# A change to a kernel

A Trainium2 kernel in raw Bass. Each change is traced through the code before it is run; then its result is given, and at the end why.

## The kernel

This version passes the check below. Parts that the changes do not touch are left out, as marked.

~~~python
from contextlib import ExitStack
import concourse.bass as bass
from concourse import mybir
F32 = mybir.dt.float32
BF16 = mybir.dt.bfloat16
F16 = mybir.dt.float16
I32 = mybir.dt.int32
U32 = mybir.dt.uint32
U16 = mybir.dt.uint16
ALU = mybir.AluOpType
ACT = mybir.ActivationFunctionType
AX = mybir.AxisListType
P = 128
# ... lines 14 to 16 left out
ARENA = 52900
SMALL = 3420
class Handoff:
    def __init__(self, ready, freed, slots, first=0):
        self.ready, self.freed, self.slots, self.first = ready, freed, slots, first
    def after(self, jobs):
        assert jobs % 2 == 0
# ... lines 24 to 37 left out
class Chain:
# ... lines 39 to 44 left out
    def wait(self, but=0):
        if self.n > but:
            self.eng.wait_ge(self.sem, self.n - but)
def gps_layer(nc, x, src, dst, norm_g, norm_b, W1, a_src1, a_dst1, b1, W2, a_src2, a_dst2, b2, Wu, bu,
              w_qkv, w_proj, b_proj, router_w, w_gate, w_up, w_down, ws_gate, ws_up, ws_down, sg_w, sg_b,
              out, upto=99, dbg=None):
    N, D = x.shape
    KD = D // P
    NT = 10
    T = N // NT
    E = src.shape[0]
    EC = E // T
    H1, C1 = a_src1.shape
    H2, C2 = a_src2.shape
    NH = 12
    DG = 3
    G = -(-N // DG)
    NBK = NT * DG
    CW = DG * G
    NCH = (E + NBK * (P - 1)) // P
    NCH += NCH % 2
    SRS = 512
# ... lines 67 to 69 left out
    assert T * NT == N and T * EC == E and T <= P and G <= 512 and NTM % 2 == 1
    NG = [(i * G, min(G, N - i * G)) for i in range(DG)]
    with ExitStack() as ctx:
        def sem(name):
            return ctx.enter_context(nc.semaphore(name))
        arena = ctx.enter_context(nc.sbuf_tensor("arena", [P, ARENA], F32))
        ps = [ctx.enter_context(nc.psum_tensor(f"bank{i}", [P, 512], F32)) for i in range(8)]
        def words(off, n, dt=F32):
            v = arena[:, off:off + n]
            return v if dt == F32 else v.bitcast(dt)
        small_at = [0]
        def small(n, dt=F32):
            w = n if dt in (F32, I32, U32) else (n + 1) // 2
            v = words(small_at[0], w, dt)
            small_at[0] += w
            assert small_at[0] <= SMALL, small_at
# ... lines 86 to 90 left out
        iota_i = small(G, I32)
        route1 = small_at[0]
        ones_b = small(P, BF16)
        tri = small(P, BF16)
        triinc = small(P, BF16)
        later = small(EC, BF16)
        iota = small(G)
        iota_h = small(G + 1, F16)
# ... lines 99 to 116 left out
        slot_i = small(EC, I32)
        edge_v = small(EC, I32)
        bucket_row = small(NCH)
        offs_i = small(NCH, I32)
        junk8 = small(8)
        A0 = SMALL
        B0 = A0 + NT * D
        F0 = B0 + NT * D
        C0 = F0 + 4 * 193 * NT
# ... lines 126 to 128 left out
        assert G0 + 6700 <= ARENA
# ... lines 130 to 134 left out
        edge_table = scratch("edge_table", [P * NCH, 1], I32)
# ... lines 136 to 138 left out
        s_const = sem("const_ready")
        s_iota = sem("iota_step")
        s_edges = sem("edges_in")
        s_gb = sem("gain_bias_in")
        s_x = [sem(f"x_in{g}") for g in range(5)]
        s_avec = sem("avec_in")
        s_w1 = sem("w1_in")
        s_stats = sem("ln_stats")
        s_std = sem("ln_std")
        s_xn = sem("xn_ready")
        s_oh = sem("edge_onehot")
        s_tot = sem("edge_totals")
        s_br = sem("edge_base_ready")
        s_cnt = sem("bucket_counts")
        s_chunks = sem("bucket_chunks")
        s_starts = sem("bucket_starts")
        s_startrow = sem("start_row")
        s_cmp = sem("chunk_cmp")
        s_bk = sem("chunk_bucket")
        s_rank = sem("rank_ready")
        s_rankfree = sem("rank_taken")
        s_slot = sem("slots_ready")
        s_inval = sem("table_invalid")
        s_invmem = sem("invalid_words")
        s_scat = sem("edges_scattered")
        s_tabin = sem("table_in")
        s_wa = sem("wa_ready")
        s_h1ones = sem("h1_ones")
        s_dve = sem("dve_step")
        s_act = sem("act_step")
        s_pool = sem("pool_step")
        s_dbg = sem("dbg")
        s_offs = sem("chunk_offsets")
        s_fin_taken = sem("gnn_taken")
        s_zero = sem("slots_zeroed")
        XT = Handoff(sem("banks_filled"), [sem("banks_taken_act"), sem("banks_taken_dve")], 4)
        HH = XT.after(4 * NT)
        xs = words(A0, NT * D).rearrange("p (t d) -> p t d", t=NT)
        xm = words(B0, NT * D).rearrange("p (t d) -> p t d", t=NT)
        avec = words(B0, 2 * D)
        xnT = words(C0, KD * N).rearrange("p (k n) -> p k n", k=KD)
        xmT = words(D0, KD * N).rearrange("p (k n) -> p k n", k=KD)
        w1x = words(E0, 776 * KD).rearrange("p (k h n) -> p k h n", k=KD, h=2)
        h1 = words(F0, 772 * NT).rearrange("p (t h c) -> p t h c", t=NT, h=H1)
        ttr_junk = words(F0, 4 * C1).rearrange("p (b c) -> p b c", b=4)
        g = G0
        onehot = words(g, EC * NBK // 2, BF16).rearrange("p (c b) -> p c b", c=EC)
        g += EC * NBK // 2
        base0 = words(g, EC * NBK // 2, BF16).rearrange("p (c b) -> p c b", c=EC)
        g += EC * NBK // 2
        EC1 = EC - P
        base1 = words(g, EC1 * NBK // 2, BF16).rearrange("p (c b) -> p c b", c=EC1)
        g += EC1 * NBK // 2
        ef = words(g, 6 * EC).rearrange("p (i c) -> p i c", i=6)
        src_i, dst_i, src_f, dst_f, st_f, dg_f = [ef[:, i, :] for i in range(6)]
        g += 6 * EC
        tot0 = words(g, NBK // 2, BF16)
        g += NBK // 2
        tot1 = words(g, NBK // 2, BF16)
        g += NBK // 2
        chb = words(g, 4)
        g += 4
        startrow = words(g, NBK // 2, BF16)
        g += NBK // 2
# ... lines 203 to 211 stand in the diff
        m = A0 + 2 * D * KD
        kbuf = words(m, 2 * D).rearrange("p (b n) -> p b n", b=2)
        m += 2 * D
        vbuf = words(m, 2 * KD * 129).rearrange("p (b k n) -> p b k n", b=2, k=KD)
        m += 2 * KD * 129
        ohs = words(m, 4 * 64, BF16).rearrange("p (b n) -> p b n", b=4)
        m += 4 * 64
        ohd = words(m, 4 * 210, BF16).rearrange("p (b n) -> p b n", b=4)
        m += 4 * 210
        vtab = words(m, NCH, I32)
        m += NCH
        vtmp = words(m, NCH, I32)
        m += NCH
        srow = words(m, NCH)
# ... lines 226 to 232 stand in the diff
        counts_flat = words(A0, CW16, U16)[:, 0:NT * CW]
        counts = counts_flat.rearrange("p (t n) -> p t n", t=NT)
        m = A0 + CW16
        wout = [words(w, 384 * 2 * KD).rearrange("p (k n) -> p k n", k=2 * KD) for w in (m, E0)]
        m += 384 * 2 * KD
        mrow = words(m, 2 * 384).rearrange("p (b n) -> p b n", b=2)
        m += 2 * 384
        assert m <= A0 + 2 * D * KD + 2 * D + 2 * KD * 129
        m = G0
        qbuf = words(m, 2 * G).rearrange("p (b n) -> p b n", b=2)
        m += 2 * G
        ebuf = words(m, 2 * G).rearrange("p (b n) -> p b n", b=2)
        m += 2 * G
        rbuf = words(m, 2 * G).rearrange("p (b n) -> p b n", b=2)
        m += 2 * G
        dbuf = words(m, G)
        m += G
# ... lines 250 to 255 left out
        assert m <= ARENA, m
# ... lines 257 to 281 left out
        out1 = [words(m + h * NT * C1, NT * C1).rearrange("p (t c) -> p t c", t=NT) for h in range(H1)]
        m += H1 * NT * C1
        assert m <= F0
# ... lines 285 to 306 left out
        assert m <= ARENA - D, m
        out1T = words(lat0, KD * N).rearrange("p (k n) -> p k n", k=KD)
        assert KD * N <= 9 * N
        h2 = words(F0, NT * H2 * (C2 + 1)).rearrange("p (t h c) -> p t h c", t=NT, h=H2)
        m = F0 + NT * H2 * (C2 + 1)
# ... lines 312 to 315 left out
        assert m <= C0
        x2 = words(A0, NT * D).rearrange("p (t d) -> p t d", t=NT)
        wub = words(B0, H2 * D).rearrange("p (h n) -> p h n", h=H2)
# ... lines 319 to 347 left out
        for first, H in ((0, H1), (H1, H2)):
# ... lines 349 to 358 left out
        xf = words(B0, NT * D).rearrange("p (t d) -> p t d", t=NT)
        xfT = words(F0, KD * N).rearrange("p (k n) -> p k n", k=KD)
        wsgu = words(F0 + KD * N, KD * 2 * HS).rearrange("p (k n) -> p k n", k=KD)
        m = F0 + KD * N + KD * 2 * HS
# ... lines 363 to 373 left out
        assert m <= 36004, m
# ... lines 375 to 379 left out
        WB = [ARENA - 3 * KD * D, B0]
        assert m <= WB[0], (m, WB)
# ... lines 382 to 393 left out
        assert m <= 36004, m
        NGB = 6
        gath = words(B0, NGB * D).rearrange("p (b n) -> p b n", b=NGB)
        route_at = [route0]
        def route(n, dt=F32):
            w = n if dt in (F32, I32, U32) else (n + 1) // 2
            v = words(route_at[0], w, dt)
            route_at[0] += w
            assert route_at[0] <= route1, (route_at, route1)
# ... lines 403 to 421 left out
        sloti = route(2 * NT, I32).rearrange("p (k t) -> p k t", k=2)
        slt_tmp = route(2 * NT * NE).rearrange("p (k t e) -> p k t e", k=2, t=NT)
        ecnt_i = route(2, I32)
# ... lines 425 to 429 left out
        etile_i = route(NTM, I32)
        eused_i = route(NE, I32)
        s_dummy = None
        block = ctx.enter_context(nc.Block())
        tp, dv, sc, pl = nc.tensor, nc.vector, nc.scalar, nc.gpsimd
# ... lines 435 to 439 left out
        if upto == 1:
            HH.wait_all_taken(type("L", (), {"wait_ge": lambda self, s, v: dbg_waits.append((s, v))})(), 2 * NT)
            dbg_waits += [(s_slot, 1), (s_scat, 16 * EC), (s_offs, 1), (s_zero, 16 * NTM)]
            dbg_outs += [("d_h1", h1[0:T]), ("d_s1", s1[0:T]), ("d_v", edge_v[0:T]), ("d_offs", offs_i[0:1]), ("d_xnT", xnT)]
        if upto == 2:
            dbg_waits += [(s_mixout[0], 320), (s_mixout[1], 320), (s_scat, 16 * EC), (s_zero, 16 * NTM)]
            dbg_outs += [("d_mix", mixed_dram)]
        if upto == 3:
            dbg_waits += [(s_hout, NT * H1), (s_zero, 16 * NTM)]
# ... lines 449 to 508 left out
        def ffn_sync(sp):
            sp.wait_ge(s_hout, NT * (H1 + H2))
# ... lines 511 to 535 left out
        def ffn_pool(pool):
# ... lines 537 to 539 left out
            def expert_ready(e):
                for i in range(3):
# ... lines 542 to 544 left out
                    pl.memset(junk8[0:1, 4 + i:5 + i], 0.0).then_inc(s_ewready[i], 1)
# ... lines 546 to 573 left out
        def ffn_pe(pe):
# ... lines 575 to 622 left out
            for t in range(NT):
                ins = tp.matmul(ps[6][0:NE, 0:1], picked[0:T, t, :], ones_b[0:T, 0:1], start=(t == 0), stop=(t == NT - 1))
            ins.then_inc(s_cnt, 1)
            shared_up(1)
            pe.wait_ge(s_chunks, 2)
            tp.matmul(ps[6][0:1, 8:8 + NE], ech_b[0:NE, 0:1], tri[0:NE, 0:NE], start=True, stop=True)
            tp.matmul(ps[6][0:NE, 16:17], triinc[0:NE, 0:NE], ech_b[0:NE, 0:1], start=True, stop=True).then_inc(s_starts, 1)
            pe.wait_ge(s_startrow, 2)
            o = ps[5][0:T, 0:NT * NE].rearrange("p (t e) -> p t e", t=NT)
            tp.matmul(o, tri[0:T, 0:T], picked[0:T], start=True, stop=False)
            for t in range(NT - 1):
                n = NT - 1 - t
                tp.matmul(o[:, t + 1:NT], ones_b[0:T, 0:T], picked[0:T, t:t + 1].to_broadcast([T, n, NE]),
                          start=False, stop=False)
            tp.matmul(o, ones_b[0:1, 0:T], estart[0:1, 0:NE].unsqueeze(1).to_broadcast([1, NT, NE]),
                      start=False, stop=True).then_inc(s_epre, 1)
            pe.wait_ge(s_cmp, 2)
            tp.matmul(ps[7][0:1, 0:NTM], ones_b[0:NE, 0:1], ecmp[0:NE, 0:NTM], start=True, stop=True).then_inc(s_bk, 1)
# ... lines 641 to 750 left out
        def ffn_dve(dve, step, norm_stats):
            stt = dv.scalar_tensor_tensor
# ... lines 753 to 757 left out
            for t in range(NT):
                dv.tensor_scalar(xf[0:T, t], x2[0:T, t], mv[0:T, t, 0:1], rstd[0:T, t:t + 1], ALU.subtract, ALU.mult)\
# ... lines 760 to 777 left out
            for k in range(2):
                step(dv.tensor_tensor(oh[0:T, k], iota[0:T, 0:NE].unsqueeze(1).to_broadcast([T, NT, NE]),
                                      ixf[0:T, k].unsqueeze(2).to_broadcast([T, NT, NE]), ALU.is_equal))
            step.wait()
            dv.tensor_tensor(picked[0:T], oh[0:T, 0], oh[0:T, 1], ALU.add).then_inc(s_picked, 1)
            m0 = mx8[0:T, :, 0:1]
            step(dv.tensor_tensor(ex[0:T], lg[0:T, :, 0:NE], m0.to_broadcast([T, NT, NE]), ALU.subtract))
            dv.tensor_tensor(ex2[0:T], mx8[0:T, :, 0:2], m0.to_broadcast([T, NT, 2]), ALU.subtract).then_inc(s_exin, 1)
            dve.wait_ge(s_cnt, 2)
            step(dv.tensor_scalar(ecnt_i[0:NE, 0:1], ps[6][0:NE, 0:1], float(P - 1), None, ALU.add))
            step.wait()
            step(dv.tensor_scalar(ecnt_i[0:NE, 1:2], ecnt_i[0:NE, 0:1], 7, None, ALU.arith_shift_right))
            step.wait()
            dv.tensor_copy(ech_b[0:NE, 0:1], ecnt_i[0:NE, 1:2]).then_inc(s_chunks, 1)
            dve.wait_ge(s_starts, 2)
            dv.tensor_scalar(estart[0:1], ps[6][0:1, 8:8 + NE], float(P), None, ALU.mult).then_inc(s_startrow, 1)
            step(dv.tensor_copy(eend[0:NE], ps[6][0:NE, 16:17]))
            step.wait()
            dv.tensor_scalar(ecmp[0:NE, 0:NTM], iota[0:NE, 0:NTM], eend[0:NE], None, ALU.is_ge).then_inc(s_cmp, 1)
            dve.wait_ge(s_epre, 1)
            slots = ps[5][0:T, 0:NT * NE].rearrange("p (t e) -> p t e", t=NT)
            for k in range(2):
                step(dv.tensor_tensor(slt_tmp[0:T, k], slots, oh[0:T, k], ALU.mult))
            step.wait()
            step(dv.tensor_reduce(slotf[0:T], slt_tmp[0:T], AX.X, ALU.add))
            step.wait()
            dv.tensor_copy(sloti[0:T], slotf[0:T]).then_inc(s_sloti, 1)
            dve.wait_ge(s_bk, 2)
            step(dv.tensor_scalar(eused_i[0:1], ps[6][0:1, 8:8 + NE], 1.0, None, ALU.add))
            step.wait()
            dv.tensor_scalar(etile_i[0:1], ps[7][0:1, 0:NTM], float(NE - 1), None, ALU.min).then_inc(s_et, 1)
            dve.wait_ge(s_exout, 2)
            step(dv.tensor_reduce(esum[0:T], ex[0:T], AX.X, ALU.add))
# ... lines 811 to 813 left out
            step(dv.tensor_tensor(pk[0:T], ex2[0:T], erec[0:T].unsqueeze(2).to_broadcast([T, NT, 2]), ALU.mult))
            step.wait()
            step(dv.tensor_reduce(psum2[0:T], pk[0:T], AX.X, ALU.add))
            step.wait()
            step(dv.reciprocal(prec[0:T], psum2[0:T]))
            step(dv.tensor_scalar(oma[0:T], alpha[0:T], -1.0, 1.0, ALU.mult, ALU.add))
            step.wait()
            step(dv.tensor_tensor(prec[0:T], prec[0:T], oma[0:T], ALU.mult))
            step.wait()
            step(dv.tensor_tensor(gate[0:T], pk[0:T], prec[0:T].unsqueeze(2).to_broadcast([T, NT, 2]), ALU.mult))
            def shared_h(t):
# ... lines 825 to 828 left out
                dv.tensor_tensor(sg_h[0:T, t % 2], ps[2 * (t % 2) + 1][0:T, 0:HS], sg_s[0:T, t % 2], ALU.mult).then_inc(s_sh, 1)
            def shared_out(t):
                for hf in range(2):
                    dve.wait_ge(s_sdn, 2 * t + hf + 1)
                    cols = x2[0:T, t, hf * 384:(hf + 1) * 384]
                    stt(out=cols, in0=ps[6 + hf][0:T, 0:384], scalar=alpha[0:T, t:t + 1], in1=cols,
                        op0=ALU.mult, op1=ALU.add).then_inc(s_sout, 1)
# ... lines 836 to 842 left out
            def tile(j, b):
                for i in range(2):
                    dve.wait_ge(s_silu, 2 * j + 1 + i)
                    dve.wait_ge(s_up, 2 * j + 1 + i)
                    dv.tensor_tensor(hh[:, b, i * 384:(i + 1) * 384], ps[2 + i][:, 0:384], gs[:, b, i * 384:(i + 1) * 384],
                                     ALU.mult).then_inc(s_h, 1)
# ... lines 849 to 858 left out
            for q in range(2 * NT):
# ... lines 860 to 863 left out
                stt(out=x2[0:T, t], in0=gath[0:T, q % NGB], scalar=gate[0:T, t, k:k + 1], in1=x2[0:T, t],
                    op0=ALU.mult, op1=ALU.add).then_inc(s_comb, 1)
# ... lines 866 to 874 left out
        def _(sp):
            sp.dma_start(src_i.bitcast(I32)[0:T], src.rearrange("(p c) -> p c", p=T)).then_inc(s_edges, 16)
            sp.dma_start(dst_i.bitcast(I32)[0:T], dst.rearrange("(p c) -> p c", p=T)).then_inc(s_edges, 16)
            for g in range(5):
                rows_dma(sp, xs[0:T, 2 * g:2 * g + 2], x_rows[:, 2 * g:2 * g + 2], s_x[g])
            sp.dma_start(avec[:, 0:D], a_src1.rearrange("h c -> (h c)").partition_broadcast(P)).then_inc(s_avec, 16)
            sp.dma_start(avec[:, D:2 * D], a_dst1.rearrange("h c -> (h c)").partition_broadcast(P)).then_inc(s_avec, 16)
            for hf in range(2):
                sp.dma_start(w1x[:, :, hf, 0:384], W1[:, hf * 384:(hf + 1) * 384].rearrange("(k p) n -> p k n", p=P)).then_inc(s_w1, 16)
# ... lines 884 to 890 left out
            sp.wait_ge(s_slot, 1)
            sp.wait_ge(s_bk, 1)
            sp.dma_start(biasb, bu.partition_broadcast(P)).then_inc(s_bias, 16)
            sp.dma_start(bias2, b_proj.partition_broadcast(P)).then_inc(s_bias, 16)
            sp.wait_ge(s_scat, 16 * EC)
# ... lines 896 to 904 left out
            sp.wait_ge(s_den, KD * DG)
            load_wout(1)
            sp.wait_ge(s_mixT, KD * DG)
# ... lines 908 to 925 left out
            sp.wait_ge(s_ptused, NT * (H1 + H2))
            sp.wait_ge(s_t, NT * (H1 + H2))
            sp.wait_ge(s_e, NT * (H1 + H2))
# ... lines 929 to 938 left out
        def _(pool):
            step = Chain(pool, s_pool)
            step(pl.memset(ident, 0.0))
            pl.memset(ones, 1.0).then_inc(s_const, 1)
            pl.memset(zeros, 0.0).then_inc(s_const, 1)
            pl.memset(ones_b, 1.0).then_inc(s_const, 1)
            pl.memset(epst, EPS).then_inc(s_const, 1)
            step(pl.memset(tri, 1.0))
            step(pl.memset(triinc, 1.0))
            step(pl.memset(later, 1.0))
            step(pl.iota(iota_i, pattern=[[1, G]], base=0, channel_multiplier=0))
            step.wait()
            pl.affine_select(out=ident, in_=ident, compare_op=ALU.not_equal, fill=1.0, base=0,
                             pattern=[[-1, P]], channel_multiplier=1).then_inc(s_const, 1)
            pl.affine_select(out=tri, in_=tri, compare_op=ALU.is_ge, fill=0.0, base=-1,
                             pattern=[[1, P]], channel_multiplier=-1).then_inc(s_const, 1)
            pl.affine_select(out=triinc, in_=triinc, compare_op=ALU.is_ge, fill=0.0, base=0,
                             pattern=[[1, P]], channel_multiplier=-1).then_inc(s_const, 1)
            pl.affine_select(out=later, in_=later, compare_op=ALU.is_ge, fill=0.0, base=-1,
                             pattern=[[1, EC]], channel_multiplier=-1).then_inc(s_const, 1)
            pl.tensor_copy(iota, iota_i).then_inc(s_const, 1)
            pl.tensor_copy(iota_h[:, 0:G], iota_i).then_inc(s_const, 1)
            pl.memset(invalid, P * SRS).then_inc(s_invmem, 1)
            pool.wait_ge(s_invmem, 1)
            pl.dma_start(edge_table.rearrange("(p c) a -> p (c a)", p=P), invalid).then_inc(s_inval, 16)
            pool.wait_ge(s_inval, 16)
            pool.wait_ge(s_slot, 1)
            for c in range(EC):
                pl.indirect_dma_start(edge_table[:, :], bass.IndirectOffsetOnAxis(ap=slot_i[0:T, c:c + 1], axis=0),
                                      edge_v[0:T, c:c + 1], None).then_inc(s_scat, 16)
            if upto < 6:
                return
            ffn_pool(pool)
        @block.tensor
        def _(pe):
            def transposes(which, srct):
                for t in range(NT):
                    pe.wait_ge(s_xn, which * NT + t + 1)
                    for hf in range(2):
                        q = (which * NT + t) * 2 + hf
                        XT.wait_free(pe, q)
                        for i in range(3):
                            k = 3 * hf + i
# ... lines 982 to 1003 stand in the diff
                cs = slice(RC * j, RC * j + RC)
                tp.matmul(o, tri[0:T, 0:T], onehot[0:T, cs, :], start=True, stop=False)
                tp.matmul(o, ones_b[:, 0:T], base0[:, cs, :], start=False, stop=False)
                if RC * j >= P:
                    c1 = slice(RC * j - P, RC * j - P + RC)
# ... lines 1009 to 1018 stand in the diff
            for t in range(NT):
                for hf in range(2):
                    q = 2 * t + hf
                    HH.wait_free(pe, q)
                    for k in range(KD):
# ... lines 1024 to 1029 stand in the diff
            pe.wait_ge(s_wkv, 16)
            def kv_accumulate(t):
                pe.wait_ge(s_kfeat, 2 * t + 2)
                pe.wait_ge(s_vsb, 2 * t + 2)
                for pr in range(KD):
                    ins = tp.matmul(ps[4 + pr // 3][:, (pr % 3) * 129:(pr % 3) * 129 + 129],
                                    kbuf[0:T, t % 2, pr * P:(pr + 1) * P], vbuf[0:T, t % 2, pr, :],
                                    start=(t == 0 and pr % 3 == 0), stop=(t == NT - 1 and pr % 3 == 2),
                                    skip_group_check=True)
                ins.then_inc(s_kvused, 1)
            for t in range(NT):
                for hf in range(2):
# ... lines 1042 to 1058 left out
            steps = [(mb, i) for mb in range(KD) for i in range(DG)]
# ... lines 1060 to 1067 left out
            def chunk_products(i):
                for j in range(2 * i, min(2 * i + 2, NCH)):
# ... lines 1070 to 1072 left out
                    tp.matmul(ps[4 + j % 2][0:T, 0:G], ohs[:, j % 4, 0:T], ohd[:, j % 4, 0:G],
# ... lines 1074 to 1111 left out
            assert 2 * pair >= NCH
# ... lines 1113 to 1115 left out
            pe.wait_ge(s_acc, NCH)
# ... lines 1117 to 1126 left out
            def row_to_banks(r):
                pe.wait_ge(s_diag, r + 1)
                for i in range(DG):
# ... lines 1130 to 1151 left out
            heads(1, H1, C1, h1, 0)
            if upto < 4:
                return
            pe.wait_ge(s_hout, NT * H1)
            for t in range(NT):
                for hf in range(2):
# ... lines 1158 to 1160 left out
                    for i in range(3):
                        c = c0 + i * P
                        if c // C1 == (c + P - 1) // C1:
                            ins = tp.transpose(ps[q % 4][:, i * T:(i + 1) * T],
                                               out1[c // C1][0:T, t, c % C1:c % C1 + P], ident[0:T, 0:T])
                        else:
                            a, n = c // C1, C1 - c % C1
                            tp.matmul(ps[q % 4][0:n, i * T:(i + 1) * T], out1[a][0:T, t, c % C1:C1], ident[0:T, 0:T],
# ... lines 1169 to 1182 left out
            heads(2, H2, C2, h2, H1)
            if upto < 5:
                return
            pe.wait_ge(s_hout, NT * (H1 + H2))
# ... lines 1187 to 1206 left out
        def _(act):
# ... lines 1208 to 1224 left out
            act.wait_ge(s_const, 10)
# ... lines 1226 to 1234 left out
            def take_h1(q):
                t = q // 2
                HH.wait_filled(act, q)
                sc.activation(h1[0:T, t, 0:2, 0:C1], ps[q % 4][0:T, 0:384].rearrange("p (h c) -> p h c", h=2), ACT.Copy)
                HH.taken(sc.activation(s1[0:T, t, 0].rearrange("p s a -> p (s a)"), ps[q % 4][0:T, 384:388], ACT.Copy), q)
            act.wait_ge(s_inval, 16)
            for t in range(NT):
                take_h1(2 * t)
# ... lines 1243 to 1251 left out
            for s in range(KD * DG):
                n = NG[s % DG][1]
# ... lines 1254 to 1263 left out
            for st in range(NT):
                if st >= 2:
                    act.wait_ge(s_mskT, st - 1)
                elif st == 0:
                    act.wait_ge(s_mixrow, 2 * NT)
                    act.wait_ge(s_acc, NCH)
                sc.activation(tbuf[0:T, st % 2], counts[0:T, st, 0:N], ACT.Copy).then_inc(s_cf, 1)
            def copy_row(kind, n):
                r = row_no(kind, n)
                for i in range(DG):
# ... lines 1274 to 1298 left out
            heads(H1, 0)
# ... lines 1300 to 1312 left out
            heads(H2, H1)
            if upto < 5:
                return
            for t in range(0, NT, 2):
                O2.wait_filled(act, t)
                act.wait_ge(s_b2, 16)
                for h in range(H2):
                    ins = sc.activation(out2T[0:C2, h, t * T:(t + 1) * T], ps[t % 4][0:C2, h * T:(h + 1) * T],
                                        ACT.Identity, bias=b2col[0:C2, h:h + 1])
                O2.taken(ins, t)
            if upto < 6:
                return
            ffn_act(act)
        @block.vector
# ... lines 1327 to 1406 stand in the diff
                        dve.wait_ge(waits[t // 2], 32)
                    for i in range(2):
                        ins = dv.bn_stats(stats[0:T, t, 6 * i:6 * i + 6], xt[0:T, t, i * 384:(i + 1) * 384])
                    step(ins)
                step.wait()
                for t in range(NT):
                    ins = dv.bn_aggr(mv[0:T, t, :], stats[0:T, t, :])
                return ins
            norm_stats(xs, s_x).then_inc(s_stats, 1)
            dve.wait_ge(s_std, 1)
            step(dv.reciprocal(rstd[0:T], std[0:T]))
            step.wait()
            for t in range(NT):
                dv.tensor_scalar(xs[0:T, t], xs[0:T, t], mv[0:T, t, 0:1], rstd[0:T, t:t + 1], ALU.subtract, ALU.mult)\
# ... lines 1421 to 1427 left out
            norm_stats(xs).then_inc(s_stats, 1)
            dve.wait_ge(s_std, 2)
            step(dv.reciprocal(rstd[0:T], std[0:T]))
            step.wait()
            for t in range(NT):
                dv.tensor_scalar(xm[0:T, t], xs[0:T, t], mv[0:T, t, 0:1], rstd[0:T, t:t + 1], ALU.subtract, ALU.mult)\
                    .then_inc(s_xn, 1)
            dve.wait_ge(s_gb, 48)
            for t in range(NT):
                q = (NT + t) * 2 + 1
                XT.wait_filled(dve, q)
                for i in range(3):
# ... lines 1440 to 1453 stand in the diff
            step(dv.memset(vbuf[0:T, :, :, P:P + 1], 1.0))
            step.wait()
            for t in range(NT):
                for hf in range(2):
                    dve.wait_ge(s_kexp, 2 * t + hf + 1)
                    if t >= 2:
                        dve.wait_ge(s_kvused, t - 1)
                    stt(out=kbuf[0:T, t % 2, hf * 384:(hf + 1) * 384], in0=ebuf[0:T, hf, 0:384], scalar=1.0,
                        in1=rbuf[0:T, hf, 0:384], op0=ALU.min, op1=ALU.add).then_inc(s_kfeat, 1)
                for hf in range(2):
                    dve.wait_ge(s_vready, 2 * t + hf + 1)
                    dv.tensor_copy(vbuf[0:T, t % 2, 3 * hf:3 * hf + 3, 0:P],
                                   ps[2 + hf][0:T, 0:384].rearrange("p (k n) -> p k n", k=3)).then_inc(s_vsb, 1)
            dve.wait_ge(s_bias, 32)
            step(dv.tensor_tensor(biasb, biasb, bias2, ALU.add))
# ... lines 1469 to 1473 left out
            for b in range(2):
                acc = ps[4 + b][:, 0:387].rearrange("p (k n) -> p k n", k=3)
                for hd in range(2):
                    r = slice(64 * hd, 64 * hd + 64)
                    dv.tensor_copy(kvb[r, 3 * b:3 * b + 3, 64 * hd:64 * hd + 64], acc[r, :, 64 * hd:64 * hd + 64])
                    ins = dv.tensor_copy(ksb[r, 3 * b:3 * b + 3, 64 * hd:64 * hd + 64],
                                         acc[r, :, 128:129].to_broadcast([64, 3, 64]))
            ins.then_inc(s_kvblk, 1)
            def mix_out(s):
                mb, i = s // DG, s % DG
# ... lines 1484 to 1489 left out
                dv.tensor_tensor(mixT[:, mb, n0:n0 + n], ps[2 + s % 2][:, 0:n], dbuf[:, 0:n], ALU.mult).then_inc(s_mixT, 1)
# ... lines 1491 to 1494 left out
            step(dv.tensor_scalar(vtmp, vtab, 9, None, ALU.arith_shift_right))
            step(dv.tensor_scalar(vtab, vtab, SRS - 1, None, ALU.bitwise_and))
# ... lines 1497 to 1502 left out
            def onehots(j):
                if j >= NCH:
# ... lines 1505 to 1507 left out
                dv.tensor_scalar(ohs[:, j % 4, 0:T], iota_h[:, 0:T], srow[:, j:j + 1], None, ALU.is_equal)
                dv.tensor_scalar(ohd[:, j % 4, 0:G], iota_h[:, 0:G], dcol[:, j:j + 1], None, ALU.is_equal)\
                    .then_inc(s_ohb, 1)
            def count_pair(i):
                for j in range(2 * i, min(2 * i + 2, NCH)):
                    off = dve.value_load(offs_i[0:1, j:j + 1], min_val=0, max_val=(NBK - 1) * G)
                    o = counts_flat[0:T, bass.ds(off, G)]
# ... lines 1515 to 1517 left out
                    dv.tensor_tensor(o, o, ps[4 + j % 2][0:T, 0:G], ALU.add).then_inc(s_acc, 1)
                    onehots(j + 2)
            dve.wait_ge(s_offs, 1)
# ... lines 1521 to 1523 left out
            for s in range(KD * DG):
                n = NG[s % DG][1]
# ... lines 1526 to 1528 left out
                stt(out=qbuf[:, s % 2, 0:n], in0=ebuf[:, s % 2, 0:n], scalar=1.0, in1=rbuf[:, s % 2, 0:n],
                    op0=ALU.min, op1=ALU.add).then_inc(s_qfeat, 1)
# ... lines 1531 to 1536 left out
            mix_out(KD * DG - 1)
            count_pair(pair)
            pair += 1
            for q in range(2 * NT):
# ... lines 1541 to 1547 left out
                dv.tensor_tensor(mrow[0:T, q % 2], ps[q % 2][0:T, 0:384],
                                 biasb[0:T, hf * 384:(hf + 1) * 384], ALU.add).then_inc(s_mixrow, 1)
# ... lines 1550 to 1553 left out
            dve.wait_ge(s_acc, NCH)
            for st in range(NT):
                dve.wait_ge(s_mskT, st + 1)
                for i, (a, n) in enumerate([(0, 4), (4, 4), (8, 2)]):
                    dv.tensor_scalar(mask[0:T, a:a + n, st * T:(st + 1) * T],
                                     ps[(st % 2) * 4 + i][0:T, 0:n * T].rearrange("p (d m) -> p d m", d=n), 0.0, MASKED,
                                     ALU.is_equal, ALU.mult).then_inc(s_mask, 1)
            dve.wait_ge(s_mask, 3 * NT)
            dve.wait_ge(s_w2, 48)
            for k in range(KD):
                for h in range(H2):
                    for s in range(2):
                        step.wait(but=3)
                        ins = dv.tensor_tensor_reduce(junk[:, s, h * C2:(h + 1) * C2], w2x[:, k, h * C2:(h + 1) * C2],
                                                      avec2[:, s * 192 + h * C2:s * 192 + (h + 1) * C2], 1.0, 0.0,
                                                      ALU.mult, ALU.add, w2x[:, k, 192 + 2 * s + h:193 + 2 * s + h])
                        step(ins)
            step.wait()
            dv.memset(junk8[:, 3:4], 0.0).then_inc(s_wa2, 1)
            dve.wait_ge(s_wa2, 1)
            def heads(H, C, first, score, dest):
                def diag(kind, n, col):
# ... lines 1576 to 1578 left out
                    dv.tensor_tensor(diags[0:T, r % 2].rearrange("p (t m) -> p t m", t=NT),
                                     ident[0:T, 0:T].unsqueeze(1).to_broadcast([T, NT, T]),
                                     col.unsqueeze(2).to_broadcast([T, NT, T]), ALU.mult).then_inc(s_diag, 1)
                def largest(n, dt):
                    if dt == 0:
                        dve.wait_ge(s_row, 3 * row_no("s", n) + 3)
                    step.wait(but=1)
                    step(dv.tensor_tensor_reduce(junk[0:T, dt % 2], mask[0:T, dt], rowbuf[0:T, 0], 1.0, -3.0e38,
                                                 ALU.add, ALU.max, smax[0:T, dt:dt + 1]))
                def dst_rows(n):
                    ssrc, sdst = score(n - first)
                    step.wait()
                    step(dv.tensor_tensor(zt[0:T], smax[0:T], sdst, ALU.add))
                    step(dv.tensor_scalar(s02[0:T, n % 2], ssrc, SLOPE, None, ALU.mult))
                    step.wait()
                    step(stt(out=mt[0:T], in0=zt[0:T], scalar=SLOPE, in1=zt[0:T], op0=ALU.mult, op1=ALU.max))
# ... lines 1595 to 1597 left out
                    step(stt(out=brow[0:T], in0=sdst, scalar=SLOPE, in1=mt[0:T], op0=ALU.mult, op1=ALU.subtract))
# ... lines 1599 to 1601 left out
                def rows_out(n):
# ... lines 1603 to 1612 left out
                    for dt in range(NT):
                        dv.tensor_scalar(dest(n - first, dt), ps[3 + dt // 2][0:T, (dt % 2) * (C + 1):(dt % 2) * (C + 1) + C],
                                         rec[0:T, dt:dt + 1], None, ALU.mult).then_inc(s_hout, 1)
                def weigh(n, st):
# ... lines 1617 to 1620 left out
                    stt(out=ptile[0:T, j % NPT], in0=tbuf[0:T, j % 2], scalar=1.0, in1=counts[0:T, st, 0:N],
                        op0=ALU.min, op1=ALU.mult).then_inc(s_pt, 1)
# ... lines 1623 to 1625 left out
                for n in range(first, first + H):
# ... lines 1627 to 1633 left out
                    for st in range(NT):
# ... lines 1635 to 1640 left out
                        stt(out=tbuf[0:T, j % 2], in0=rowbuf[0:T, 1], scalar=ssrc[:, st:st + 1], in1=ubuf[0:T, j % 2],
                            op0=ALU.add, op1=ALU.max).then_inc(s_t, 1)
# ... lines 1643 to 1648 left out
            heads(H1, C1, 0, lambda h: (s1[0:T, :, h // 2, 0, h % 2], s1[0:T, :, h // 2, 1, h % 2]),
# ... lines 1650 to 1652 left out
            for t in range(NT):
                q = 2 * t + 1
                OT.wait_filled(dve, q)
                for i in range(3):
                    ins = dv.tensor_scalar(out1T[:, 3 + i, t * T:(t + 1) * T], ps[q % 4][:, i * T:(i + 1) * T],
                                           b1col[:, 3 + i:4 + i], None, ALU.add)
# ... lines 1659 to 1665 left out
            heads(H2, C2, H1, lambda h: (s2[0:T, :, 0, h], s2[0:T, :, 1, h]), lambda h, dt: out2[0:T, dt, h])
# ... lines 1667 to 1669 left out
            for t in range(1, NT, 2):
                O2.wait_filled(dve, t)
                for h in range(H2):
                    ins = dv.tensor_scalar(out2T[0:C2, h, t * T:(t + 1) * T], ps[t % 4][0:C2, h * T:(h + 1) * T],
                                           b2col[0:C2, h:h + 1], None, ALU.add)
                O2.taken(ins, t)
            for t in range(NT):
                dve.wait_ge(s_res[t % 2], 64 * (t // 2 + 1))
                step(dv.tensor_tensor(mixin[0:T, t % 2], mixin[0:T, t % 2], xin[0:T, t % 2], ALU.add))
                step.wait()
                for hf in range(2):
                    q = 2 * t + hf
                    dve.wait_ge(s_fin, q + 1)
                    ins = dv.tensor_tensor(x2[0:T, t, hf * 384:(hf + 1) * 384], ps[q % 2][0:T, 0:384],
                                           mixin[0:T, t % 2, hf * 384:(hf + 1) * 384], ALU.add)
# ... lines 1685 to 1687 left out
                dv.memset(junk8[:, 2:3], 0.0).then_inc(s_resfree, 1)
# ... lines 1689 to 1714 left out
~~~

## The check

Each version is built for the chip and then run in the instruction-level simulator with its race detector on. The run must end, and the outputs must be finite and agree with the reference within bounds. A version can fail by a data race, a semaphore race, a deadlock, NaN or inf, wrong values, a read of memory that it has not written, or a refusal by the build. The simulator fills memory that was never written with NaN and refuses most reads of bytes that still belong to an earlier tile.

## Change 1, to the kernel above

~~~diff
--- before.py
+++ after.py
@@ -203,9 +203,11 @@
         cmpb = words(g, NCH // 2, BF16)
         g += NCH // 2
         assert g <= ARENA, g
-        rank_tmp = words(F0 + 768, 960).rearrange("p (i c b) -> p i c b", i=2, c=16)
-        rank = words(F0 + 2048, EC)
-        invalid = words(F0 + 2304, NCH, I32)
+        invalid = words(g, NCH, I32)
+        g += NCH
+        assert g <= ARENA, g
+        rank_tmp = words(F0 - 1120, 960).rearrange("p (i c b) -> p i c b", i=2, c=16)
+        rank = words(F0 - 160, EC)
         RC = 16
         RJ = EC // RC
         wkv = words(A0, 2 * D * KD).rearrange("p (k n) -> p k n", k=KD)
@@ -226,7 +228,7 @@
         m += NCH
         dcol = words(m, NCH)
         m += NCH
-        assert m <= F0, (m, F0)
+        assert m <= F0 - 1120, (m, F0)
         wq = words(E0, D * KD).rearrange("p (k n) -> p k n", k=KD)
         mixT = words(D0, KD * N).rearrange("p (k n) -> p k n", k=KD)
         CW16 = NT * CW // 2 + 1
@@ -982,22 +984,18 @@
                             ins = tp.transpose(ps[q % 4][:, i * T:(i + 1) * T], srct[0:T, t, k * P:(k + 1) * P],
                                                ident[0:T, 0:T])
                         XT.filled(ins)
-            pe.wait_ge(s_const, 10)
-            pe.wait_ge(s_oh, 1)
-            for b in range(NBK):
-                tp.matmul(ps[4][:, b:b + 1], onehot[0:T, 0:P, b], ones_b[0:T, 0:1], start=True, stop=True)
-            for b in range(NBK):
-                ins = tp.matmul(ps[5][0:EC1, b:b + 1], onehot[0:T, P:EC, b], ones_b[0:T, 0:1], start=True, stop=True)
-            ins.then_inc(s_tot, 1)
-            pe.wait_ge(s_br, 1)
-            tp.matmul(ps[4][0:NBK, 32:33], tot0[:, :], ones_b[:, 0:1], start=True, stop=False)
-            tp.matmul(ps[4][0:NBK, 32:33], tot1[0:EC1, :], ones_b[0:EC1, 0:1], start=False, stop=True).then_inc(s_cnt, 1)
-            pe.wait_ge(s_chunks, 1)
-            tp.matmul(ps[5][0:1, 0:NBK], chb.bitcast(BF16)[0:NBK, 0:1], tri[0:NBK, 0:NBK], start=True, stop=True)
-            tp.matmul(ps[5][0:NBK, 32:33], triinc[0:NBK, 0:NBK], chb.bitcast(BF16)[0:NBK, 0:1],
-                      start=True, stop=True).then_inc(s_starts, 1)
-            pe.wait_ge(s_startrow, 1)
-            for j in range(RJ):
+            def edge_counts():
+                pe.wait_ge(s_br, 1)
+                tp.matmul(ps[4][0:NBK, 32:33], tot0[:, :], ones_b[:, 0:1], start=True, stop=False)
+                tp.matmul(ps[4][0:NBK, 32:33], tot1[0:EC1, :], ones_b[0:EC1, 0:1], start=False, stop=True).then_inc(s_cnt, 1)
+            def edge_starts():
+                pe.wait_ge(s_chunks, 1)
+                tp.matmul(ps[5][0:1, 0:NBK], chb.bitcast(BF16)[0:NBK, 0:1], tri[0:NBK, 0:NBK], start=True, stop=True)
+                tp.matmul(ps[5][0:NBK, 32:33], triinc[0:NBK, 0:NBK], chb.bitcast(BF16)[0:NBK, 0:1],
+                          start=True, stop=True).then_inc(s_starts, 1)
+            def edge_rank(j):
+                if j == 0:
+                    pe.wait_ge(s_startrow, 1)
                 if j >= 2:
                     pe.wait_ge(s_rankfree, j - 1)
                 o = ps[6 + j % 2][0:T, 0:RC * NBK]
@@ -1009,10 +1007,18 @@
                     tp.matmul(o, ones_b[0:EC1, 0:T], base1[0:EC1, c1, :], start=False, stop=False)
                 tp.matmul(o, ones_b[0:1, 0:T], startrow[0:1, 0:NBK].unsqueeze(1).to_broadcast([1, RC, NBK]),
                           start=False, stop=True).then_inc(s_rank, 1)
-            pe.wait_ge(s_cmp, 1)
-            tp.matmul(ps[4][0:1, 64:64 + NCH], ones_b[0:NBK, 0:1], cmpb[0:NBK, 0:NCH], start=True, stop=True).then_inc(s_bk, 1)
+            def chunk_buckets():
+                pe.wait_ge(s_cmp, 1)
+                tp.matmul(ps[4][0:1, 64:64 + NCH], ones_b[0:NBK, 0:1], cmpb[0:NBK, 0:NCH], start=True, stop=True).then_inc(s_bk, 1)
+            pe.wait_ge(s_const, 10)
             transposes(0, xs)
             transposes(1, xm)
+            pe.wait_ge(s_oh, 1)
+            for b in range(NBK):
+                tp.matmul(ps[4][:, b:b + 1], onehot[0:T, 0:P, b], ones_b[0:T, 0:1], start=True, stop=True)
+            for b in range(NBK):
+                ins = tp.matmul(ps[5][0:EC1, b:b + 1], onehot[0:T, P:EC, b], ones_b[0:T, 0:1], start=True, stop=True)
+            ins.then_inc(s_tot, 1)
             XT.wait_all_taken(pe, 4 * NT)
             pe.wait_ge(s_wa, 1)
             pe.wait_ge(s_w1, 32)
@@ -1024,6 +1030,15 @@
                         ins = tp.matmul(ps[q % 4][0:T, 0:388], xmT[:, k, t * T:(t + 1) * T], w1x[:, k, hf, :],
                                         start=(k == 0), stop=(k == KD - 1))
                     HH.filled(ins)
+                if t == 0:
+                    edge_counts()
+                elif t == 1:
+                    edge_starts()
+                elif 2 * t - 3 <= RJ:
+                    edge_rank(2 * t - 4)
+                    edge_rank(2 * t - 3)
+                if 2 * t - 2 == RJ:
+                    chunk_buckets()
             if upto < 2:
                 return
             HH.wait_all_taken(pe, 2 * NT)
@@ -1327,80 +1342,6 @@
         def _(dve):
             step = Chain(dve, s_dve)
             stt = dv.scalar_tensor_tensor
-            dve.wait_ge(s_edges, 32)
-            dve.wait_ge(s_const, 10)
-            step(dv.tensor_copy(src_f[0:T], src_i.bitcast(I32)[0:T]))
-            step(dv.tensor_copy(dst_f[0:T], dst_i.bitcast(I32)[0:T]))
-            step.wait()
-            step(dv.tensor_scalar(st_f[0:T], src_f[0:T], float(T), None, ALU.is_ge))
-            step(dv.tensor_scalar(dg_f[0:T], dst_f[0:T], float(G), None, ALU.is_ge))
-            for k in range(2, NT):
-                step.wait()
-                step(stt(out=st_f[0:T], in0=src_f[0:T], scalar=float(k * T), in1=st_f[0:T], op0=ALU.is_ge, op1=ALU.add))
-            for k in range(2, DG):
-                step.wait()
-                step(stt(out=dg_f[0:T], in0=dst_f[0:T], scalar=float(k * G), in1=dg_f[0:T], op0=ALU.is_ge, op1=ALU.add))
-            step.wait()
-            step(stt(out=src_f[0:T], in0=st_f[0:T], scalar=-float(T), in1=src_f[0:T], op0=ALU.mult, op1=ALU.add))
-            step(stt(out=dst_f[0:T], in0=dg_f[0:T], scalar=-float(G), in1=dst_f[0:T], op0=ALU.mult, op1=ALU.add))
-            step(stt(out=st_f[0:T], in0=st_f[0:T], scalar=float(DG), in1=dg_f[0:T], op0=ALU.mult, op1=ALU.add))
-            step.wait()
-            step(stt(out=src_f[0:T], in0=src_f[0:T], scalar=float(SRS), in1=dst_f[0:T], op0=ALU.mult, op1=ALU.add))
-            step.wait()
-            dv.tensor_copy(edge_v[0:T], src_f[0:T])
-            dv.tensor_tensor(onehot[0:T], iota[0:T, 0:NBK].unsqueeze(1).to_broadcast([T, EC, NBK]),
-                             st_f[0:T].unsqueeze(2).to_broadcast([T, EC, NBK]), ALU.is_equal).then_inc(s_oh, 1)
-            dve.wait_ge(s_avec, 32)
-            dve.wait_ge(s_w1, 32)
-            for k in range(KD):
-                for h in range(H1):
-                    for s in range(2):
-                        step.wait(but=3)
-                        ins = dv.tensor_tensor_reduce(ttr_junk[:, (2 * h + s) % 4], w1x[:, k, h // 2, (h % 2) * C1:(h % 2 + 1) * C1],
-                                                      avec[:, s * D + h * C1:s * D + (h + 1) * C1], 1.0, 0.0,
-                                                      ALU.mult, ALU.add, w1x[:, k, h // 2, 384 + 2 * s + h % 2:385 + 2 * s + h % 2])
-                        step(ins)
-            step.wait()
-            dv.memset(junk8[:, 0:1], 0.0).then_inc(s_wa, 1)
-            dve.wait_ge(s_tot, 1)
-            step(dv.tensor_copy(tot0, ps[4][:, 0:NBK]))
-            step(dv.tensor_copy(tot1[0:EC1], ps[5][0:EC1, 0:NBK]))
-            step.wait()
-            dv.tensor_tensor(base0, tot0.unsqueeze(1).to_broadcast([P, EC, NBK]),
-                             later.unsqueeze(2).to_broadcast([P, EC, NBK]), ALU.mult)
-            dv.tensor_tensor(base1[0:EC1], tot1[0:EC1].unsqueeze(1).to_broadcast([EC1, EC1, NBK]),
-                             tri[0:EC1, 0:EC1].unsqueeze(2).to_broadcast([EC1, EC1, NBK]), ALU.mult).then_inc(s_br, 1)
-            dve.wait_ge(s_cnt, 1)
-            chi = chb.bitcast(I32)
-            step(dv.tensor_scalar(chi[0:NBK, 1:2], ps[4][0:NBK, 32:33], float(P - 1), None, ALU.add))
-            step.wait()
-            step(dv.tensor_scalar(chi[0:NBK, 2:3], chi[0:NBK, 1:2], 7, None, ALU.arith_shift_right))
-            step.wait()
-            dv.tensor_copy(chb.bitcast(BF16)[0:NBK, 0:1], chi[0:NBK, 2:3]).then_inc(s_chunks, 1)
-            dve.wait_ge(s_starts, 1)
-            dv.tensor_scalar(startrow[0:1, 0:NBK], ps[5][0:1, 0:NBK], float(P), None, ALU.mult).then_inc(s_startrow, 1)
-            step(dv.tensor_copy(junk8[0:NBK, 0:1], ps[5][0:NBK, 32:33]))
-            step.wait()
-            dv.tensor_scalar(cmpb[0:NBK, 0:NCH], iota[0:NBK, 0:NCH], junk8[0:NBK, 0:1], None, ALU.is_ge).then_inc(s_cmp, 1)
-            for j in range(RJ):
-                dve.wait_ge(s_rank, j + 1)
-                cs = slice(RC * j, RC * j + RC)
-                step.wait(but=1)
-                ins = dv.tensor_tensor(rank_tmp[0:T, j % 2], ps[6 + j % 2][0:T, 0:RC * NBK].rearrange("p (c b) -> p c b", c=RC),
-                                       onehot[0:T, cs, :], ALU.mult)
-                ins.then_inc(s_rankfree, 1)
-                dve.wait_ge(s_rankfree, j + 1)
-                step(dv.tensor_reduce(rank[0:T, cs], rank_tmp[0:T, j % 2], AX.X, ALU.add))
-            step.wait()
-            step(dv.tensor_copy(slot_i[0:T], rank[0:T]))
-            step.wait()
-            step(dv.tensor_scalar(src_i.bitcast(I32)[0:T], slot_i[0:T], P - 1, None, ALU.bitwise_and))
-            step(dv.tensor_scalar(dst_i.bitcast(I32)[0:T], slot_i[0:T], 7, None, ALU.arith_shift_right))
-            step.wait()
-            stt(out=slot_i[0:T], in0=src_i.bitcast(I32)[0:T], scalar=float(NCH), in1=dst_i.bitcast(I32)[0:T],
-                op0=ALU.mult, op1=ALU.add).then_inc(s_slot, 1)
-            dve.wait_ge(s_bk, 1)
-            dv.tensor_scalar(offs_i[0:1], ps[4][0:1, 64:64 + NCH], float(NBK - 1), float(G), ALU.min, ALU.mult).then_inc(s_offs, 1)
             def norm_stats(xt, waits=None):
                 for t in range(NT):
                     if waits and t % 2 == 0:
@@ -1440,14 +1381,104 @@
                     ins = dv.tensor_scalar(xmT[:, 3 + i, t * T:(t + 1) * T], ps[q % 4][:, i * T:(i + 1) * T],
                                            gcol[:, 3 + i:4 + i], bcol[:, 3 + i:4 + i], ALU.mult, ALU.add)
                 XT.taken(ins, q)
+            dve.wait_ge(s_edges, 32)
+            dve.wait_ge(s_const, 10)
+            step(dv.tensor_copy(src_f[0:T], src_i.bitcast(I32)[0:T]))
+            step(dv.tensor_copy(dst_f[0:T], dst_i.bitcast(I32)[0:T]))
+            step.wait()
+            step(dv.tensor_scalar(st_f[0:T], src_f[0:T], float(T), None, ALU.is_ge))
+            step(dv.tensor_scalar(dg_f[0:T], dst_f[0:T], float(G), None, ALU.is_ge))
+            for k in range(2, NT):
+                step.wait()
+                step(stt(out=st_f[0:T], in0=src_f[0:T], scalar=float(k * T), in1=st_f[0:T], op0=ALU.is_ge, op1=ALU.add))
+            for k in range(2, DG):
+                step.wait()
+                step(stt(out=dg_f[0:T], in0=dst_f[0:T], scalar=float(k * G), in1=dg_f[0:T], op0=ALU.is_ge, op1=ALU.add))
+            step.wait()
+            step(stt(out=src_f[0:T], in0=st_f[0:T], scalar=-float(T), in1=src_f[0:T], op0=ALU.mult, op1=ALU.add))
+            step(stt(out=dst_f[0:T], in0=dg_f[0:T], scalar=-float(G), in1=dst_f[0:T], op0=ALU.mult, op1=ALU.add))
+            step(stt(out=st_f[0:T], in0=st_f[0:T], scalar=float(DG), in1=dg_f[0:T], op0=ALU.mult, op1=ALU.add))
+            step.wait()
+            step(stt(out=src_f[0:T], in0=src_f[0:T], scalar=float(SRS), in1=dst_f[0:T], op0=ALU.mult, op1=ALU.add))
+            step.wait()
+            dv.tensor_copy(edge_v[0:T], src_f[0:T])
+            dv.tensor_tensor(onehot[0:T], iota[0:T, 0:NBK].unsqueeze(1).to_broadcast([T, EC, NBK]),
+                             st_f[0:T].unsqueeze(2).to_broadcast([T, EC, NBK]), ALU.is_equal).then_inc(s_oh, 1)
+            dve.wait_ge(s_avec, 32)
+            dve.wait_ge(s_w1, 32)
+            for k in range(KD):
+                for h in range(H1):
+                    for s in range(2):
+                        step.wait(but=3)
+                        ins = dv.tensor_tensor_reduce(ttr_junk[:, (2 * h + s) % 4], w1x[:, k, h // 2, (h % 2) * C1:(h % 2 + 1) * C1],
+                                                      avec[:, s * D + h * C1:s * D + (h + 1) * C1], 1.0, 0.0,
+                                                      ALU.mult, ALU.add, w1x[:, k, h // 2, 384 + 2 * s + h % 2:385 + 2 * s + h % 2])
+                        step(ins)
+            step.wait()
+            dv.memset(junk8[:, 0:1], 0.0).then_inc(s_wa, 1)
+            def edge_totals():
+                dve.wait_ge(s_tot, 1)
+                step(dv.tensor_copy(tot0, ps[4][:, 0:NBK]))
+                step(dv.tensor_copy(tot1[0:EC1], ps[5][0:EC1, 0:NBK]))
+                step.wait()
+                dv.tensor_tensor(base0, tot0.unsqueeze(1).to_broadcast([P, EC, NBK]),
+                                 later.unsqueeze(2).to_broadcast([P, EC, NBK]), ALU.mult)
+                dv.tensor_tensor(base1[0:EC1], tot1[0:EC1].unsqueeze(1).to_broadcast([EC1, EC1, NBK]),
+                                 tri[0:EC1, 0:EC1].unsqueeze(2).to_broadcast([EC1, EC1, NBK]), ALU.mult).then_inc(s_br, 1)
+            def bucket_chunks():
+                dve.wait_ge(s_cnt, 1)
+                chi = chb.bitcast(I32)
+                step(dv.tensor_scalar(chi[0:NBK, 1:2], ps[4][0:NBK, 32:33], float(P - 1), None, ALU.add))
+                step.wait()
+                step(dv.tensor_scalar(chi[0:NBK, 2:3], chi[0:NBK, 1:2], 7, None, ALU.arith_shift_right))
+                step.wait()
+                dv.tensor_copy(chb.bitcast(BF16)[0:NBK, 0:1], chi[0:NBK, 2:3]).then_inc(s_chunks, 1)
+            def bucket_starts():
+                dve.wait_ge(s_starts, 1)
+                dv.tensor_scalar(startrow[0:1, 0:NBK], ps[5][0:1, 0:NBK], float(P), None, ALU.mult).then_inc(s_startrow, 1)
+                step(dv.tensor_copy(junk8[0:NBK, 0:1], ps[5][0:NBK, 32:33]))
+                step.wait()
+                dv.tensor_scalar(cmpb[0:NBK, 0:NCH], iota[0:NBK, 0:NCH], junk8[0:NBK, 0:1], None, ALU.is_ge).then_inc(s_cmp, 1)
+            def edge_rank(j):
+                dve.wait_ge(s_rank, j + 1)
+                cs = slice(RC * j, RC * j + RC)
+                step.wait(but=1)
+                ins = dv.tensor_tensor(rank_tmp[0:T, j % 2], ps[6 + j % 2][0:T, 0:RC * NBK].rearrange("p (c b) -> p c b", c=RC),
+                                       onehot[0:T, cs, :], ALU.mult)
+                ins.then_inc(s_rankfree, 1)
+                dve.wait_ge(s_rankfree, j + 1)
+                step(dv.tensor_reduce(rank[0:T, cs], rank_tmp[0:T, j % 2], AX.X, ALU.add))
+            def edge_slots():
+                step.wait()
+                step(dv.tensor_copy(slot_i[0:T], rank[0:T]))
+                step.wait()
+                step(dv.tensor_scalar(src_i.bitcast(I32)[0:T], slot_i[0:T], P - 1, None, ALU.bitwise_and))
+                step(dv.tensor_scalar(dst_i.bitcast(I32)[0:T], slot_i[0:T], 7, None, ALU.arith_shift_right))
+                step.wait()
+                stt(out=slot_i[0:T], in0=src_i.bitcast(I32)[0:T], scalar=float(NCH), in1=dst_i.bitcast(I32)[0:T],
+                    op0=ALU.mult, op1=ALU.add).then_inc(s_slot, 1)
+                dve.wait_ge(s_bk, 1)
+                dv.tensor_scalar(offs_i[0:1], ps[4][0:1, 64:64 + NCH], float(NBK - 1), float(G), ALU.min, ALU.mult).then_inc(s_offs, 1)
             dve.wait_ge(s_wa, 1)
             dve.wait_ge(s_inval, 16)
             dv.memset(h1[0:T, :, :, C1:C1 + 1], 1.0).then_inc(s_h1ones, 1)
-            for t in range(NT):
+            def take_h1(t):
                 q = 2 * t + 1
                 HH.wait_filled(dve, q)
                 dv.tensor_copy(h1[0:T, t, 2:4, 0:C1], ps[q % 4][0:T, 0:384].rearrange("p (h c) -> p h c", h=2))
                 HH.taken(dv.tensor_copy(s1[0:T, t, 1].rearrange("p s a -> p (s a)"), ps[q % 4][0:T, 384:388]), q)
+            edge_totals()
+            for t in range(NT):
+                take_h1(t)
+                if t == 0:
+                    bucket_chunks()
+                elif t == 1:
+                    bucket_starts()
+                elif 2 * t - 3 <= RJ:
+                    edge_rank(2 * t - 4)
+                    edge_rank(2 * t - 3)
+                if 2 * t - 2 == RJ:
+                    edge_slots()
             if upto < 2:
                 return
             HH.wait_all_taken(dve, 2 * NT)
~~~

### Trace

1. Hunks in order.
   - Hunk 1: `invalid` moves from F0+2304 to the running `g` pointer, with an assert. `rank_tmp` moves to F0-1120 (960 words) and `rank` to F0-160 (EC words).
   - Hunk 2: the assert behind `dcol` tightens to F0-1120.
   - Hunks 3 and 4 (PE): the edge matmuls become functions. `transposes(0, xs)` and `transposes(1, xm)` now precede the one-hot totals. Banks 4, 5, 6 and 7; semaphores s_oh, s_tot, s_br, s_cnt, s_chunks, s_starts, s_startrow, s_rank, s_rankfree, s_cmp, s_bk.
   - Hunk 5 (PE): these functions are called between the h1 tiles.
   - Hunk 6 (DVE): the edge preparation, the `avec` products and the rank work leave the head of the stream.
   - Hunk 7 (DVE): edge preparation and `avec` products return after both layer norms and the xmT evacuation. The remainder is interleaved with `take_h1`.

2. Sizes. KD = 6 gives D = 768, and A0 = 3420, NT = 10. Then B0 = 11100, F0 = 18780 and C0 = F0+7720 = 26500. NBK = 30, and 2·16·30 = 960 matches `rank_tmp`. `rank` fits exactly below F0 if EC = 160, so RJ = 10 and EC1 = 32. That EC is inferred, since the shapes are not printed. A consistent N is 1250, with T = 125, E = 20000 and NCH = (20000+3810)//128 = 186.

3. Does `invalid` fit at g? The words from G0 are 2400 + 2400 + 480 + 960 + 15 + 15 + 4 + 15 + 93 = 6382, and 186 more make 6568. If D0 = C0+KD·N and E0 = D0+KD·N, then G0 = 26500+15000+4656 = 46156. The end is 52724 words, or 210896 bytes, against 52900 words, or 211600 bytes. It fits by 704 bytes. The exact G0 lines are left out, but the printed `assert G0 + 6700 <= ARENA` covers 6568.

4. Does the tightened assert hold? 3420 + 9216 = 12636; +1536 = 14172; +1548 = 15720; +256 +840 = 16816; four NCH rows add 744, giving 17560. The limit is 17660, so it holds.

5. Do `rank_tmp` and `rank` clash with `xm`? They cover 17660..18780, which lies in xm tiles 8 and 9. DVE writes `rank_tmp` only after `dve.wait_ge(s_rank, j + 1)`. PE raises s_rank in matmuls issued after `transposes(1, xm)`, and the Trainium skill's TensorE page says matmuls complete in program order. The reads of xm are therefore over. This place closes.

6. Interleaving, first trips.
   - DVE `edge_totals` waits s_tot, which PE raises before the h1 loop, and raises s_br.
   - PE t=0 fills q=0,1, then waits s_br and raises s_cnt. DVE takes q=1, then raises s_chunks.
   - PE t=1 fills q=2,3, waits s_chunks and raises s_starts. DVE takes q=3 and raises s_startrow and s_cmp.
   - PE t=2 needs banks 0 and 1 back, which DVE gives at t=0 and ACT on its own stream. It then runs rank 0 and 1, and DVE consumes both at t=2.

7. Middle and last trips. At t=4, j=4,5: PE waits s_rankfree 3 and 4, the first met at DVE t=3 (j=2 gives 3, j=3 gives 4). At t=6, 2t-3 = 9 ≤ 10 runs j=8,9. The base1 slices are 0:16 and 16:32, inside EC1. Then 2t-2 = 10 = RJ calls `chunk_buckets` and `edge_slots`. At t=7, 11 > 10, so nothing runs. No cycle appears. Pool reaches `s_inval` before it waits s_slot, so DVE's wait on s_inval is also satisfied.

8. PSUM. Transposes and h1 use banks 0..3, the edge work banks 4..7. DVE reads bank 4 for `offs_i` at t=6, ahead of its takes 7..9. PE starts `kv_accumulate` on banks 4 and 5 only after `HH.wait_all_taken(pe, 2 * NT)`. No collision is visible.

9. The moved `avec` products. They read `avec[:, s * D + h * C1 : ...]`, and the printed line is `avec = words(B0, 2 * D)`, that is 11100..12636. Who else owns those words? `xm = words(B0, NT * D)` puts tile 0 at 11100..11868 and tile 1 at 11868..12636. The overlap with `avec` is total on partitions 0:T.

10. Order before the change: DVE waited `s_avec` 32, ran all 48 products, raised s_wa, and only then wrote xm by `dv.tensor_scalar(xm[0:T, t], xs[0:T, t], ...)`. The alias was safe because the reads preceded the layer norms on one engine, with `step.wait()` behind them.

11. Order after the change: DVE runs `norm_stats(xs, s_x)`, the xs normalisation, the second `norm_stats(xs)`, then writes xm tiles 0..9, then evacuates, and only then executes `dve.wait_ge(s_avec, 32)`. The layout hunk leaves `avec` at B0.

12. Could something else order the avec DMA ahead of the xm writes? SP issues `sp.dma_start(avec[:, 0:D], ...)` and its partner with no wait before them in the printed SP stream. Their completion is signalled only in s_avec. DVE's printed waits before the xm write are on s_x, s_std and its own step. The s_x DMAs are issued earlier on SP, but the DMA page states that completion is not FIFO per issuing engine and that only the full semaphore count shows a DMA's data landed; here the wait concerns different DMAs anyway. Lines 1421 to 1427 are left out. Even a wait there would order only the DMA write, while the old wait on s_avec made a second one unnecessary.

13. Consequence. The DMA write to 11100..12636 and the DVE write of xm[0], xm[1] are unordered, and so are the PE transposes of those tiles against the DMA. On the likely timing the small DMA lands first, xm overwrites it, and the products then multiply W1 by normalised node features on partitions 0:T. The attention-score columns in w1x would be finite but wrong. The values fault would exist even without the race.

14. Remaining places. `ttr_junk` at F0 is used before `h1` is written, because DVE waits s_wa before the ones memset. ACT's lines 1226 to 1234 are left out, but PE waits s_wa before filling any h1 bank, so ACT's h1 copies come later too. `src_i`, `dst_i` and the one-hot words sit at G0 onward, away from xs, xm and xnT. `junk8` keeps its order.

15. Weighing. Space, handoffs and banks hold. The decisive fault is `avec` sharing B0 with xm once the layer norms are moved in front of its use. The unordered DMA write against the DVE write should be reported first by the race detector; wrong attention scores stand behind it as the second outcome. The forecast is a data race.

Verdict before the run: it fails with a data race (chance of passing: 4 in 100).

### Result

The version failed with a data race.

~~~text
RaceCondition: Single-core race (core 0)
WRITE(arena) without proper synchronization with prior op WRITE(arena) that updates avec_in to 16, but this WRITE only waited on avec_in >= 0. The prior op is SDMA packets on HWDGE queue of SP (qSPDynamicHW) engines 0,1,2,3,4,5,6,7,8,9,10,11,12,13,14,15 (#12 on engine 0).
Prior Instruction I-64 :  SP DMACopy out=[dt.float32@arena_set+11100:[[52900, 128], [1, 768]]] in=[dt.float32@in_L0_gnn_a_src1_dram_set:[[0, 128], [1, 768]]] queue=qSPDynamicHW mode=Copy oob_is_err=True cce_op=AluOpType.bypass single_packet=False ant_dge_precooked=True  update:S[avec_in]+=16
Current Instruction I-7123 : DVE TensorScalarPtr wait:S[dve_step]>=22 out=[dt.float32@arena_set+11100:[[52900, 125], [1, 768]]] in=[dt.float32@arena_set+3420:[[52900, 125], [1, 768]], dt.float32@arena_set+2460:[[52900, 125], [1, 1]], dt.float32@arena_set+2490:[[52900, 125], [1, 1]]] op0=AluOpType.subtract reverse0=False op1=AluOpType.mult reverse1=False apply_transpose=False is_tensor_scalar_addr=False is_scalar_tensor_tensor=False is_tensor_tensor_scan=False negate_second_output=False  update:S[xn_ready]++1
~~~

## Trying a fix

Steps 9 to 13 found it: I-64's avec DMA and I-7123's xm[0] write meet at arena 11100, the latter at avec_in >= 0. Repair needs 1536 words outside xm; F0+768, vacated by rank_tmp, rank and invalid, stays unused until h1, behind s_wa.

~~~diff
--- before.py
+++ after.py
@@ -176,5 +176,5 @@
         xs = words(A0, NT * D).rearrange("p (t d) -> p t d", t=NT)
         xm = words(B0, NT * D).rearrange("p (t d) -> p t d", t=NT)
-        avec = words(B0, 2 * D)
+        avec = words(F0 + 768, 2 * D)
         xnT = words(C0, KD * N).rearrange("p (k n) -> p k n", k=KD)
         xmT = words(D0, KD * N).rearrange("p (k n) -> p k n", k=KD)
~~~

avec becomes 19548..21084, after ttr_junk ends at 19548 and below C0 at 26500. DVE waits s_avec before the products, and s_wa precedes the ones memset and, through PE, every h1 copy, so both the race and the wrong operand go. The other printed reuses also seem ordered: rank_tmp and rank follow s_rank, the reuse of invalid's words follows s_inval. The remaining risk is a left-out load or alias that relied on the old edge order. Chance of passing: 86 in 100.

The patched version passed the check.

The pass confirms the new place for `avec`, and with it the moved order, which no run tested hunk by hunk; the patched version was not run on a chip. The patch cures the fault, adds no wait and gives up no part of the change. The try lists `invalid` among the owners of the reused words, but `words(F0 + 2304, NCH, I32)` starts where `avec` now ends.

## Why change 1 failed

The rule comes from the DMA page of the Trainium skill: only the full semaphore count shows that a DMA's data has landed, so a later access to those words has to be ordered behind the DMA's completion. Before the change, `dve.wait_ge(s_avec, 32)` and the finished products came before any write of xm, which kept the alias safe.

A chip would be harmed: even if the DMA lands first, the code makes the products read normalised features instead of `avec` on partitions 0:T. If it lands late, it can spoil xm before the transposes. Neither was run.

The trace in hindsight. The forecast was right. Steps 9 to 12 decided it and hold: the total overlap, the order before and after the change, and the missing wait on s_avec. Recounting gives the same numbers: 6382 + 186 = 6568 words, 17560 against 17660, 48 products, and ranks 8 and 9 at t=6. Step 3 took the value of G0 from an assumed layout, and step 2 inferred EC, T and N; the message bears out T = 125. Step 12 noted the left-out lines 1421 to 1427, and the message settles that no wait on avec_in stood there. The second fault of step 13, products reading xm in place of `avec`, is absent from the patched version, which separates the buffers. Its pass in the simulator also settles the space and handoff doubts there, not on a chip.

To carry over. When work is moved later on an engine, list every buffer it reads or writes and check which other names cover those words. A wait that moves with the work may also have protected the alias's next writer.
